# A change to a kernel

A Trainium2 kernel in raw Bass. Each change is traced through the code before it is run; then its result is given, and at the end why.

## The inputs

From the reference program:

~~~python
kernel_name = 'mk_gnn_preln_d2_gnn_r8_ecd1c1'
~~~

The reference program's inputs, by name, type and shape:

~~~text
x: float32 [6250, 128]
src: int32 [100000]
dst: int32 [100000]
edge_attr_10: float32 [100000, 10]
edge_attr_4: float32 [100000, 4]
edge_type_4: int32 [100000]
edge_weight: float32 [100000]
L0_gnn_W1: float32 [4, 128, 128]
L0_gnn_root1: float32 [128, 128]
L0_gnn_b1: float32 [128]
L0_gnn_W2: float32 [4, 128, 128]
L0_gnn_root2: float32 [128, 128]
L0_gnn_b2: float32 [128]
L1_gnn_W_si_0e: float32 [32, 32]
L1_gnn_W_si_1o: float32 [32, 32]
L1_gnn_W_l1_0e: float32 [32, 32]
L1_gnn_W_l1_1o: float32 [32, 32]
L1_gnn_W_fc1: float32 [10, 100]
L1_gnn_W_fc2: float32 [100, 128]
L1_gnn_W_l2_0e: float32 [64, 32]
L1_gnn_W_l2_1o: float32 [64, 32]
~~~

## The kernel

This version passes the check below. Parts that the changes do not touch are left out, as marked.

~~~python
from contextlib import ExitStack
import numpy as np
import concourse.bass as bass
from concourse import mybir
P = 128
N = 6250
E = 100000
F = 128
R = 4
MUL = 32
G4 = 4
NBAS = 10
RN = 100
EPS = 1e-5
ST_TILES = 4
ST_EDGES = ST_TILES * P
BODY = 4
BODY_TILES = BODY * ST_TILES
WINDOW = P
NODE_STS = -(-N // P)
# ... lines 21 to 25 left out
IN_TILES = (FAST_STS + AHEAD) * ST_TILES
# ... lines 27 to 29 left out
NO_NODE = 8191
FAR = 4.0e6
PREP = 4
NODE_BLOCKS = -(-(NODE_STS * P + WINDOW) // (PREP * P)) * PREP
NODES = NODE_BLOCKS * P
PREP_STEPS = NODE_BLOCKS // PREP
OUT_STEPS = (N // P) // PREP
OUT_REST = N - OUT_STEPS * PREP * P
SRC, DST, TYP, EW, SH = 0, 1, 2, 3, 4
# ... lines 39 to 41 left out
def build(nc, d):
    f32, i32 = mybir.dt.float32, mybir.dt.int32
    ALU, ACT, AX = mybir.AluOpType, mybir.ActivationFunctionType, mybir.AxisListType
    IDX = bass.IndirectOffsetOnAxis
    ds = bass.ds
    table_rel = [nc.dram_tensor(f"table_rel{n}", [NODES * R, F], f32).ap() for n in range(2)]
    table_y = nc.dram_tensor("table_y", [NODES, F], f32).ap()
# ... lines 49 to 53 left out
    with ctx:
        def sb(name, shape, dt=f32):
            return ctx.enter_context(nc.sbuf_tensor(name, shape, dt))
        def sem(name):
            return ctx.enter_context(nc.semaphore(name))
# ... lines 59 to 67 stand in the diff
        NBR = sb("NBR", [1, 1], i32)
        MINMAX = sb("MINMAX", [P, 4])
        MMALL = sb("MMALL", [P, 4])
        WST = sb("WST", [ST_P, 4, 2])
        WIDE = sb("WIDE", [1, FAST_STS + 4])
        WREL = sb("WREL", [F, 2, R * F])
        ROOT = sb("ROOT", [F, 2, F])
        BIAS = sb("BIAS", [F, 2])
        BD = sb("BD", [P, 4, F])
        BDN = sb("BDN", [P, 4, F])
        FC1 = sb("FC1", [NBAS, RN])
        FC2 = sb("FC2", [RN, F])
        IDENT = sb("IDENT", [P, P])
        IOTAI = sb("IOTAI", [P, P], i32)
        IOTA = sb("IOTA", [P, P])
        STAGE = sb("STAGE", [P, BODY, ST_TILES], i32)
        GT = sb("GT", [P, BODY_TILES, F])
        OH = sb("OH", [P, 2, ST_TILES, WINDOW])
        GS = sb("GS", [P, 2, ST_TILES, F])
        MSG = sb("MSG", [P, 2, ST_TILES, 2, F])
        DOT = sb("DOT", [P, ST_TILES, 3, MUL])
        DSUM = sb("DSUM", [P, 2, ST_TILES, MUL])
        WBG = sb("WBG", [P, ST_TILES, MUL])
# ... lines 91 to 97 stand in the diff
        def carve(n):
            nonlocal at
            at += n
            return accf[:, at - n:at]
# ... lines 102 to 106 left out
        assert at <= 2 * NODES
        DSTS = accf[0:ST_P, 0:2 * ST_EDGES].rearrange("p (k e) -> p k e", k=2)
        DSTM = accf[0:ST_P, 2 * ST_EDGES:4 * ST_EDGES].rearrange("p (k e) -> p k e", k=2)
        BLKI = sb("BLKI", [P, E_TILES], i32)
        SMALLI = sb("SMALLI", [P, NS], i32)
# ... lines 112 to 116 left out
        s_const = sem("const_ready")
        s_settled = sem("settled")
        s_x = sem("x_loaded")
        s_w = sem("weights_loaded")
        s_bdz = sem("blocks_zeroed")
        s_bd = sem("blocks_loaded")
# ... lines 123 to 130 left out
        s_wst_in = sem("spans_back")
        s_nb = sem("bodies_known")
# ... lines 133 to 143 stand in the diff
        g_lane = sem("lane_counts")
        g_tot = sem("block_totals")
# ... lines 146 to 151 left out
        g_scat = sem("edge_rows_scattered")
        g_free = sem("edge_row_free")
# ... lines 154 to 164 stand in the diff
        msg_done = [sem(f"messages_summed{n}") for n in range(3)]
        add_done = [sem(f"sums_added{n}") for n in range(3)]
# ... lines 167 to 169 left out
        fc1_done = sem("fc1_done")
        relu_done = sem("relu_done")
        fc2_done = sem("fc2_done")
# ... lines 173 to 187 stand in the diff
        def settle(e):
            e.sem_inc(s_settled, 1)
# ... lines 190 to 197 stand in the diff
                             d[f"W{l + 1}"].rearrange("r i o -> i r o")).then_inc(s_w, 16)
                sp.dma_start(ROOT[:, l, :], d[f"root{l + 1}"]).then_inc(s_w, 16)
                sp.dma_start(BIAS[:, l:l + 1], d[f"b{l + 1}"].rearrange("(f o) -> f o", o=1)).then_inc(s_w, 16)
            sp.dma_start(FC1[:, :], d["fc1"]).then_inc(s_w, 16)
            sp.dma_start(FC2[:, :], d["fc2"]).then_inc(s_w, 16)
# ... lines 203 to 207 left out
            sp.dma_start(W0B[:, 0:FAST_STS], w0_d.to_broadcast([P, FAST_STS])).then_inc(s_wst_in, 16)
            sp.dma_start(basis_t[:, 0:IN_TILES * P], d["basis"]).then_inc(s_basis, 16)
            sp.wait_ge(s_bdz, 1)
# ... lines 211 to 218 stand in the diff
            nb = bodies(sp)
            with sp.If(nb > FAST_BODIES):
# ... lines 221 to 224 left out
                with nc.allow_non_contiguous_dma(reason="edges' basis values, one column each"):
                    with sp.Fori(0, E_TILES) as t:
                        sp.wait_ge(g_free, t + 1)
                        sp.dma_start(EROW[:, FIELDS:ROW],
                                     d["basis"][:, ds(t * P, P)].rearrange("k p -> p k")).then_inc(g_basis, 16)
                sp.wait_ge(g_free, E_TILES + 1)
                sp.dma_start(land, rows_d.rearrange("(t p) f -> p t f", p=P)[:, :, 0:FIELDS]).then_inc(g_land, 16)
                with nc.allow_non_contiguous_dma(reason="basis values, transposed"):
                    with sp.Fori(0, ALL_STS) as s:
                        sp.dma_start(basis_t[:, ds(s * ST_EDGES, ST_EDGES)],
                                     rows_d[ds(s * ST_EDGES, ST_EDGES), FIELDS:ROW].rearrange("e k -> k e")
                                     ).then_inc(g_bt, 16)
                        sp.wait_ge(g_bt, s * 16 + 16)
# ... lines 238 to 252 stand in the diff
            for s in range(BODY):
                sp.dma_start(EA[:, s, :], basis_t[:, s * ST_EDGES:(s + 1) * ST_EDGES]).then_inc(ea[s], 16)
            with sp.Fori(0, nb) as i:
                for s in range(BODY):
                    sp.wait_ge(fc1_done, i * BODY + s + 1)
# ... lines 258 to 267 stand in the diff
                sp.wait_ge(ea[s], nb * 16 + 16)
            settle(sp)
        @block.gpsimd
        def _(pool):
            pool.dma_start(DSTS, d["dst_st"]).then_inc(s_dst, 16)
            nc.gpsimd.memset(V[:, :, IN_TILES:ALL_TILES], 0.0).then_inc(s_epad, 1)
            pool.dma_start(V[:, SRC, 0:IN_TILES], d["src"]).then_inc(s_edge, 16)
            pool.dma_start(V[:, DST, 0:IN_TILES], d["dst"]).then_inc(s_edge, 16)
# ... lines 276 to 278 left out
            nc.gpsimd.memset(BD[:, :, :], 0.0).then_inc(s_bdz, 1)
            nc.gpsimd.iota(IOTAI[:, :], [[1, P]], base=0, channel_multiplier=0).then_inc(s_const, 1)
            nc.gpsimd.memset(IDENT[:, :], 0.0).then_inc(s_cstep, 1)
            pool.wait_ge(s_cstep, 1)
            nc.gpsimd.affine_select(out=IDENT[:, :], in_=IDENT[:, :], compare_op=ALU.not_equal, fill=1.0,
                                    base=0, pattern=[[-1, P]], channel_multiplier=1).then_inc(s_const, 1)
# ... lines 285 to 287 left out
            nb = bodies(pool)
            with pool.If(nb > FAST_BODIES):
# ... lines 290 to 297 left out
                pool.sem_inc(g_free, 1)
                with pool.Fori(0, E_TILES) as t:
                    pool.wait_ge(g_row, t + 1)
                    pool.wait_ge(g_basis, t * 16 + 16)
                    settle(pool)
                    pool.indirect_dma_start(out=rows_d, out_offset=IDX(ap=POSI[:, :], axis=0),
                                            in_=EROW[:, :], in_offset=None,
                                            bounds_check=ALL_TILES * P - 1, oob_is_err=False).then_inc(g_scat, 16)
                    pool.wait_ge(g_scat, t * 16 + 16)
# ... lines 307 to 313 stand in the diff
                        settle(pool)
                        for j in range(ST_TILES):
# ... lines 316 to 323 stand in the diff
            def link(ins, s=s_v):
# ... lines 325 to 343 stand in the diff
            link(nc.vector.reduce_max(WIDE[:, FAST_STS:FAST_STS + 1], WIDE[:, 0:FAST_STS], AX.X))
            nc.vector.tensor_scalar(NBR[:, :], WIDE[:, FAST_STS:FAST_STS + 1], float(GEN_BODIES - FAST_BODIES),
                                    float(FAST_BODIES), ALU.mult, ALU.add).then_inc(s_nb, 1)
            v.wait_ge(s_edge, 5 * 16)
            v.wait_ge(s_epad, 1)
# ... lines 349 to 354 stand in the diff
            with v.If(nb > FAST_BODIES):
                def glink(ins):
                    link(ins, g_v)
# ... lines 358 to 364 left out
                with v.Fori(0, NS) as b:
                    nc.vector.tensor_scalar(TMPE, BLK, IOTA[:, ds(b, 1)], None, ALU.is_equal).then_inc(g_v, 1)
                    v.wait_ge(g_v, b * 2 + done + 1)
                    nc.vector.reduce_sum(SMALL[:, 0, ds(b, 1)], TMPE, AX.X).then_inc(g_v, 1)
# ... lines 369 to 389 left out
                with v.Fori(1, NS) as b:
                    nc.vector.scalar_tensor_tensor(W0B[:, :], SLOT[:, :], SMALL[:, cur, ds(b, 1)], W0B[:, :],
                                                   ALU.is_ge, ALU.add).then_inc(g_v, 1)
# ... lines 393 to 397 left out
                with v.Fori(0, E_TILES) as t:
# ... lines 399 to 405 left out
                    nc.vector.tensor_tensor(AT, PS[:, B_OUT, 0:NS], NEXT, ALU.add).then_inc(g_v, 1)
                    v.wait_ge(g_v, t * 4 + done + 1)
                    nc.vector.tensor_tensor(ATHOT, AT, HOT, ALU.mult).then_inc(g_v, 1)
                    v.wait_ge(g_v, t * 4 + done + 2)
                    nc.vector.reduce_sum(POS[:, 0:1], ATHOT, AX.X).then_inc(g_v, 1)
                    nc.vector.tensor_tensor(NEXT, NEXT, PS[:, B_OUT, 64:64 + NS], ALU.add).then_inc(g_v, 1)
                    v.wait_ge(g_v, t * 4 + done + 4)
                    nc.vector.tensor_copy(EROW[:, 0:FIELDS], V[:, :, ds(t, 1)].rearrange("p f o -> p (f o)"))
                    nc.vector.tensor_tensor(POSI[:, :], POS[:, 0:1], POS[:, 1:2], ALU.add).then_inc(g_row, 1)
# ... lines 415 to 419 left out
            nc.vector.tensor_tensor(dst4, dst4, W0B[:, :].unsqueeze(2).to_broadcast([P, ALL_STS, ST_TILES]),
                                    ALU.subtract)
            nc.vector.scalar_tensor_tensor(V[:, TYP, :], V[:, SRC, :], float(R), V[:, TYP, :],
                                           ALU.mult, ALU.add)
            nc.vector.tensor_copy(W0I[:, 1:1 + ALL_STS], W0B[0:1, :])
            link(nc.vector.tensor_tensor(MMALL[:, 2:3], MMALL[:, 0:1], MMALL[:, 1:2], ALU.add))
            link(nc.vector.tensor_scalar(MMALL[:, 2:3], MMALL[:, 2:3], 1e-8, None, ALU.add))
# ... lines 427 to 469 stand in the diff
            def add_sums(n, half, at, bank, k):
                v.wait_ge(msg_done[n], k + 2)
                v.wait_ge(add_done[n], k + 2)
                acc = ACC[:, half, ds(at, WINDOW)] if n < 2 else ACC[:, :, ds(at, WINDOW)]
                cols = WINDOW if n < 2 else 2 * WINDOW
                sums = PS[:, B_OUT + bank, 0:cols]
                if n == 2:
                    sums = sums.rearrange("p (h w) -> p h w", h=2)
                nc.vector.tensor_tensor(acc, acc, sums, ALU.add).then_inc(add_done[n], 1)
            def rgcn(n):
                link(nc.vector.memset(PS[:, B_OUT + 1, :], 0.0))
                with v.Fori(0, nb) as i:
                    v.load(offs, W0I[0:1, ds(i * BODY, BODY)])
                    at = [window_at(s) for s in range(BODY)]
                    for s in range(BODY):
                        k = i * BODY + s
                        v.wait_ge(msg_done[n], k + 1)
                        for j in range(ST_TILES):
                            t = ds(i * BODY_TILES + s * ST_TILES + j, 1)
# ... lines 489 to 497 stand in the diff
                    at = [window_at(s) for s in range(BODY)]
                    for s in range(BODY):
                        k = i * BODY + s
                        t = ds(i * BODY_TILES + s * ST_TILES, ST_TILES)
                        four = [P, ST_TILES, 3, MUL]
                        g = GT[:, s * ST_TILES:(s + 1) * ST_TILES, :].rearrange("p v (g u) -> p v g u", u=MUL)
                        gs = GS[:, s % 2, :, :].rearrange("p v (g u) -> p v g u", u=MUL)
                        w = PS[:, B_W + s % 2, :].rearrange("p (v g u) -> p v g u", v=ST_TILES, u=MUL)
                        msg = MSG[:, s % 2, :, :, :].rearrange("p v h (g u) -> p v h g u", u=MUL)
                        sh1 = V[:, SH + 1:SH + 4, t].rearrange("p m v -> p v m").unsqueeze(3).to_broadcast(four)
                        v.wait_ge(msg_done[2], k + 1)
                        v.wait_ge(prod_done, k + 2)
                        nc.vector.tensor_tensor(OH[:, s % 2, :, :],
                                                IOTA[:, :].unsqueeze(1).to_broadcast([P, ST_TILES, WINDOW]),
# ... lines 512 to 514 left out
                        nc.vector.tensor_tensor(DOT[:, :, :, :], g[:, :, 1:4, :], sh1, ALU.mult).then_inc(d_step, 1)
# ... lines 516 to 519 left out
                        nc.vector.tensor_tensor(DSUM[:, 0, :, :], DOT[:, :, 0, :], DOT[:, :, 1, :], ALU.add
                                                ).then_inc(d_step, 1)
                        nc.vector.tensor_tensor(msg[:, :, 0, 0, :], w[:, :, 0, :], gs[:, :, 0, :], ALU.mult)
                        v.wait_ge(d_step, k * 4 + 3)
                        nc.vector.tensor_tensor(DSUM[:, 1, :, :], DSUM[:, 0, :, :], DOT[:, :, 2, :], ALU.add
                                                ).then_inc(d_step, 1)
                        nc.vector.tensor_tensor(msg[:, :, 1, 1:4, :], w[:, :, 2, :].unsqueeze(2).to_broadcast(four),
                                                gs[:, :, 1:4, :], ALU.mult)
                        nc.vector.tensor_tensor(msg[:, :, 0, 1:4, :], WBG[:, :, :].unsqueeze(2).to_broadcast(four),
                                                sh1, ALU.mult)
                        v.wait_ge(d_step, k * 4 + 4)
                        nc.vector.tensor_tensor(msg[:, :, 1, 0, :], w[:, :, 3, :], DSUM[:, 1, :, :], ALU.mult
                                                ).then_inc(prod_done, 1)
# ... lines 533 to 541 stand in the diff
                                         0.5 * float(2 * MUL) ** -0.5 * 16.0 ** -0.5 * float(RN) ** -0.5,
                                         None, ALU.mult))
            link(nc.vector.tensor_scalar(BD[0:MUL, 3, 0:MUL], BD[0:MUL, 3, 0:MUL], 3.0 ** -0.5, None, ALU.mult))
            nc.vector.tensor_copy(BDN[:, :, 0:MUL], BD[:, :, 0:MUL])
            for m in range(3):
                last = nc.vector.tensor_copy(BDN[:, :, MUL:F].rearrange("p k (u m) -> p k u m", m=3)[:, :, :, m],
                                             BD[:, :, MUL * (m + 1):MUL * (m + 2)])
# ... lines 549 to 634 stand in the diff
                                     scale=float(NBAS) ** -0.5).then_inc(relu_done, 1)
            relu(0, 0)
            with act.Fori(0, nb) as i:
                for s in range(BODY):
# ... lines 639 to 642 left out
                    for j in range(ST_TILES):
                        act.wait_ge(gathered[s * ST_TILES + j], (i + nb * 2 + 1) * 16)
                        last = nc.scalar.activation(GS[:, s % 2, j, :], GT[:, s * ST_TILES + j, :], ACT.Copy,
                                                    scale=V[:, SH, ds(i * BODY_TILES + s * ST_TILES + j, 1)])
                    last.then_inc(gs_done, 1)
                    stage_ahead(2, i, s)
        @block.tensor
# ... lines 650 to 655 stand in the diff
                pe.wait_ge(g_const, 1)
                pe.wait_ge(g_lane, 1)
                nc.tensor.matmul(PS[:, B_OUT, 0:NS], ONES, SMALL[:, 0, :], start=True, stop=True).then_inc(g_tot, 1)
                with pe.Fori(0, E_TILES) as t:
                    pe.wait_ge(g_hot, t + 1)
                    nc.tensor.matmul(PS[:, B_OUT, 0:NS], LOWER, SMALL[:, 4, :], start=True, stop=True)
                    nc.tensor.matmul(PS[:, B_OUT, 64:64 + NS], ONES, SMALL[:, 4, :], start=True,
# ... lines 663 to 702 stand in the diff
                        pe.wait_ge(oh_ready[n], k + 1)
                        pe.wait_ge(add_done[n], k + 2)
                        for j in range(ST_TILES):
                            pe.wait_ge(gathered[s * ST_TILES + j], (i + nb * n + 1) * 16)
# ... lines 707 to 719 stand in the diff
                                 start=True, stop=True).then_inc(fc1_done, 1)
            def fc2(slot):
                for j in range(ST_TILES):
                    last = nc.tensor.matmul(PS[:, B_W + slot, j * F:(j + 1) * F], HR[:, slot, j * P:(j + 1) * P],
                                            FC2[:, :], start=True, stop=True)
                last.then_inc(fc2_done, 1)
            fc1(0, 0, 1)
            fc1(1, 1, 1)
            pe.wait_ge(r_ev[2], PREP_STEPS + 1)
            pe.wait_ge(relu_done, 1)
            fc2(0)
            with pe.Fori(0, nb) as i:
                for s in range(BODY):
# ... lines 733 to 739 left out
                    pe.wait_ge(add_done[2], k + 2)
                    for h in range(2):
                        for j in range(ST_TILES):
                            last = nc.tensor.matmul(PS[:, B_OUT + s % 2, h * WINDOW:(h + 1) * WINDOW],
                                                    MSG[:, s % 2, j, h, :], OH[:, s % 2, j, :],
                                                    start=j == 0, stop=j == ST_TILES - 1)
                    last.then_inc(msg_done[2], 1)
            pe.wait_ge(add_done[2], nb * BODY + 3)
            for i in range(PREP_STEPS):
# ... lines 749 to 755 stand in the diff
def kernel(**a):
# ... lines 757 to 762 left out
    dst = np.pad(a["dst"], (0, IN_TILES * P - E), constant_values=NO_NODE)
    arrays = {
        "x": np.pad(a["x"], ((0, NODES - N), (0, 0))),
        "src": lanes(a["src"]),
        "dst": np.ascontiguousarray(dst.reshape(IN_TILES, P).T),
# ... lines 768 to 786 left out
~~~

## The check

Each version is built for the chip and then run in the instruction-level simulator with its race detector on. The run must end, and the outputs must be finite and agree with the reference within bounds. A version can fail by a data race, a semaphore race, a deadlock, NaN or inf, wrong values, a read of memory that it has not written, or a refusal by the build. The simulator fills memory that was never written with NaN and refuses most reads of bytes that still belong to an earlier tile. The race detector takes semaphore waits and drains, with what follows from them, as order. Queue order serves between TensorE's matmuls and transposes, except in the row-tile case below; on another engine it does not order a compute instruction's write after an earlier compute instruction's read, whatever the distance. It also counts as data races, when nothing orders them, two engines on one PSUM bank and 32-partition quadrant, reads included; two matmuls from different row tiles of one tiling mode into one bank and quadrant; and two Pool instructions in which different Q7 cores both read or both write the same 16 partitions, the cores being counted from each operand's start partition. A wait on an engine's compute instruction covers its earlier compute instructions. Most reads of SBUF or PSUM bytes last written under another tensor's name are refused, padding included.

## Change 1, to the kernel above

~~~diff
--- before.py
+++ after.py
@@ -59,9 +59,14 @@
         X = sb("X", [P, NODE_BLOCKS, F])
         ACC = sb("ACC", [P, 2, NODES])
         accf = ACC[:, :, :].rearrange("p h n -> p (h n)")
-        rows = [ACC[:, h, :].rearrange("p (b f) -> p b f", f=F) for h in range(2)]
-        STAT = sb("STAT", [P, 4, NODE_BLOCKS])
-        TB = sb("TB", [P, PREP, R * F])
+        BN = sb("BN", [P, NODE_BLOCKS, 6])
+        MV = sb("MV", [P, NODE_BLOCKS, 2])
+        DEV = sb("DEV", [P, 2, NODE_BLOCKS])
+        RDEV = sb("RDEV", [P, NODE_BLOCKS])
+        SHIFT = sb("SHIFT", [P, NODE_BLOCKS])
+        RW = sb("RW", [P, 2, PREP, F])
+        HT = sb("HT", [P, 2, PREP * P])
+        TB = sb("TB", [P, 2, PREP, R * F])
         V = sb("V", [P, FIELDS, ALL_TILES])
         W0B = sb("W0B", [P, ALL_STS])
         W0I = sb("W0I", [1, ALL_STS + 4], i32)
@@ -91,7 +96,8 @@
         EA = sb("EA", [NBAS, BODY, ST_EDGES])
         HR = sb("HR", [RN, 2, ST_EDGES])
         PS = ctx.enter_context(nc.psum_tensor("PS", [P, 8, 512], f32))
-        B_OUT, B_HID, B_W, B_TAB = 0, 2, 4, 6
+        B_OUT, B_HID, B_W = 0, 2, 4
+        B_TR, B_UP, B_ROOT, B_TAB, B_FIN = 1, 2, 3, 4, 6
         NS = NODE_STS
         land = accf[:, 0:ALL_TILES * FIELDS].rearrange("p (t f) -> p t f", f=FIELDS)
         at = ALL_TILES * FIELDS
@@ -133,11 +139,13 @@
         s_mm = sem("lane_range")
         s_mmall = sem("weight_range")
         s_edges = sem("edge_fields_ready")
-        s_xc = sem("centred")
-        s_sq = sem("squared")
-        s_var = sem("variance")
-        s_dev = sem("deviation")
-        s_norm = sem("normed")
+        s_bn = [sem(f"statistics{n}") for n in range(2)]
+        s_agg = [sem(f"means{n}") for n in range(2)]
+        s_var = [sem(f"variances{n}") for n in range(2)]
+        s_dev = [sem(f"deviations{n}") for n in range(2)]
+        s_rdev = [sem(f"reciprocals{n}") for n in range(2)]
+        s_stat = [sem(f"scale_and_shift{n}") for n in range(2)]
+        s_norm = [sem(f"rows_normed{n}") for n in range(2)]
         g_v = sem("regroup_chain")
         g_fill = sem("fill_ready")
         g_filled = sem("slots_filled")
@@ -154,11 +162,12 @@
         g_land = sem("fields_back")
         g_bt = sem("basis_back")
         tp_mm = [sem(f"rows_transposed{n}") for n in range(2)]
-        tp_ev = [sem(f"columns_copied{n}") for n in range(2)]
+        ht_ready = [sem(f"columns_ready{n}") for n in range(3)]
         t_mm = [sem(f"table_product{n}") for n in range(3)]
         t_ev = [[sem(f"table_copied{n}_{k}") for k in range(2)] for n in range(3)]
         t_out = [[sem(f"table_stored{n}_{k}") for k in range(2)] for n in range(3)]
-        t_free = [[sem(f"table_slot_free{n}_{k}") for k in range(2)] for n in range(3)]
+        t_free = [sem(f"table_slot_free{n}") for n in range(3)]
+        s_zero = [sem(f"sums_zeroed{h}") for h in range(2)]
         r_mm = [sem(f"root_product{n}") for n in range(3)]
         r_ev = [sem(f"root_copied{n}") for n in range(3)]
         staged = [sem(f"indices_staged{n}") for n in range(3)]
@@ -173,15 +182,16 @@
         gs_done = sem("scaled_rows_ready")
         prod_done = sem("products_done")
         d_step = sem("product_steps")
-        s_relu = sem("layer0_relu")
         x_mm = sem("update_transposed")
         x_ev = sem("update_added")
         f_mm = sem("final_product")
         f_add = sem("final_added")
         s_out = sem("result_stored")
         block = ctx.enter_context(nc.Block())
-        HT = [1, 0, 1]
-        SUMS = [0, 1]
+        def step_cols(i):
+            return ds(i * PREP * P, PREP * P)
+        def step_blocks(i):
+            return ds(i * PREP, PREP)
         def bodies(e):
             e.wait_ge(s_nb, 1)
             return e.value_load(NBR[0:1, 0:1], min_val=FAST_BODIES, max_val=GEN_BODIES)
@@ -190,8 +200,7 @@
         @block.sync
         def _(sp):
             for n in range(3):
-                for k in range(2):
-                    sp.sem_inc(t_free[n][k], 1)
+                sp.sem_inc(t_free[n], 2)
             sp.dma_start(X[:, :, :], d["x"].rearrange("(b p) f -> p b f", p=P)).then_inc(s_x, 16)
             for l in range(2):
                 sp.dma_start(WREL[:, l, :].rearrange("i (r o) -> i r o", r=R),
@@ -211,8 +220,9 @@
             for q in range(G4):
                 r = slice(MUL * q, MUL * q + MUL)
                 k = min(q, 1)
-                sp.dma_start(BD[r, 0, r], d[f"l1_{k}"]).then_inc(s_bd, 16)
-                sp.dma_start(BD[r, 1, r], d[f"si{k}"]).then_inc(s_bd, 16)
+                rx = r if q == 0 else slice(MUL + q - 1, F, 3)
+                sp.dma_start(BD[rx, 0, r], d[f"l1_{k}"]).then_inc(s_bd, 16)
+                sp.dma_start(BD[rx, 1, r], d[f"si{k}"]).then_inc(s_bd, 16)
                 sp.dma_start(BD[r, 2, r], d[f"l2_{k}"][0:MUL, :]).then_inc(s_bd, 16)
                 sp.dma_start(BD[r, 3, r], d[f"l2_{k}"][MUL:2 * MUL, :]).then_inc(s_bd, 16)
             sp.wait_ge(s_basis, 16)
@@ -238,15 +248,16 @@
                         settle(sp)
             def table_out(n, width, dst):
                 dst = dst.rearrange("(c p) f -> p c f", p=P)
-                with sp.Fori(0, PREP_STEPS) as i:
-                    for k in range(2):
-                        for e in range(2):
-                            sp.wait_ge(t_ev[n][e], i * 2 + k + 2)
-                        sp.dma_start(dst[:, ds(i * PREP + 2 * k, 2), :],
-                                     TB[:, 2 * k:2 * k + 2, 0:width]).then_inc(t_out[n][k], 16)
-                    for k in range(2):
-                        sp.wait_ge(t_out[n][k], i * 16 + 16)
-                        sp.sem_inc(t_free[n][k], 1)
+                def store(i, parity):
+                    for e in range(2):
+                        sp.wait_ge(t_ev[n][e], i * 2 + 4)
+                    sp.dma_start(dst[:, step_blocks(i), :], TB[:, parity, :, 0:width]).then_inc(t_out[n][parity], 16)
+                store(0, 0)
+                with sp.Fori(0, PREP_STEPS // 2) as j:
+                    for q in range(2):
+                        store(j * 2 + 1 + q, 1 - q)
+                        sp.wait_ge(t_out[n][q], j * 16 + 16)
+                        sp.sem_inc(t_free[n], 1)
             for n in range(2):
                 table_out(n, R * F, table_rel[n].rearrange("(n r) f -> n (r f)", r=R))
             table_out(2, F, table_y)
@@ -258,10 +269,10 @@
                     sp.dma_start(EA[:, s, :], basis_t[:, ds((i * BODY + BODY + s) * ST_EDGES, ST_EDGES)]
                                  ).then_inc(ea[s], 16)
             with sp.Fori(0, OUT_STEPS) as i:
-                sp.wait_ge(f_add, i + 2)
+                sp.wait_ge(f_add, i + 3)
                 sp.dma_start(d["out"][ds(i * PREP * P, PREP * P), :].rearrange("(c p) f -> p c f", p=P),
                              X[:, ds(i * PREP, PREP), :]).then_inc(s_out, 16)
-            sp.wait_ge(f_add, OUT_STEPS + 2)
+            sp.wait_ge(f_add, OUT_STEPS + 3)
             sp.dma_start(d["out"][OUT_STEPS * PREP * P:N, :], X[0:OUT_REST, OUT_STEPS * PREP, :]).then_inc(s_out, 16)
             sp.wait_ge(s_out, 16 * (OUT_STEPS + 1))
             for s in range(BODY):
@@ -307,7 +318,7 @@
                     pool.sem_inc(g_free, 1)
             def gathers(n, table):
                 for k in range(2):
-                    pool.wait_ge(t_out[n][k], PREP_STEPS * 16)
+                    pool.wait_ge(t_out[n][k], (PREP_STEPS + 1 - k) // 2 * 16)
                 with pool.Fori(0, nb) as i:
                     for s in range(BODY):
                         pool.wait_ge(staged[n], i * BODY + s + 1)
@@ -316,8 +327,13 @@
                             pool.indirect_dma_start(out=GT[:, s * ST_TILES + j, :], out_offset=None, in_=table,
                                                     in_offset=IDX(ap=STAGE[:, s, j:j + 1], axis=0)
                                                     ).then_inc(gathered[s * ST_TILES + j], 16)
-            for n, table in enumerate([*table_rel, table_y]):
-                gathers(n, table)
+            gathers(0, table_rel[0])
+            gathers(1, table_rel[1])
+            pool.wait_ge(ht_ready[1], PREP_STEPS)
+            nc.gpsimd.memset(ACC[:, 0, :], 0.0).then_inc(s_zero[0], 1)
+            pool.wait_ge(x_mm, PREP_STEPS)
+            nc.gpsimd.memset(ACC[:, 1, :], 0.0).then_inc(s_zero[1], 1)
+            gathers(2, table_y)
         @block.vector
         def _(v):
             count = {}
@@ -325,19 +341,45 @@
                 count[s.name] = count.get(s.name, 0) + 1
                 ins.then_inc(s, 1)
                 v.wait_ge(s, count[s.name])
+            def statistics(n, i):
+                for c in range(PREP):
+                    b = ds(i * PREP + c, 1)
+                    last = nc.vector.bn_stats(BN[:, b, :].rearrange("p o k -> p (o k)"),
+                                              X[:, b, :].rearrange("p o f -> p (o f)"))
+                last.then_inc(s_bn[n], 1)
+                v.wait_ge(s_bn[n], i + 1)
+                for c in range(PREP):
+                    b = ds(i * PREP + c, 1)
+                    last = nc.vector.bn_aggr(MV[:, b, :].rearrange("p o k -> p (o k)"),
+                                             BN[:, b, :].rearrange("p o k -> p (o k)"))
+                last.then_inc(s_agg[n], 1)
+                v.wait_ge(s_agg[n], i + 1)
+            def variances(n, blocks):
+                nc.vector.tensor_scalar(DEV[:, 0, blocks], MV[:, blocks, 1], EPS, None, ALU.add
+                                        ).then_inc(s_var[n], 1)
+            def scale_and_shift(n, blocks, i):
+                v.wait_ge(s_dev[n], i + 1)
+                nc.vector.reciprocal(RDEV[:, blocks], DEV[:, 1, blocks]).then_inc(s_rdev[n], 1)
+                v.wait_ge(s_rdev[n], i + 1)
+                nc.vector.scalar_tensor_tensor(SHIFT[:, blocks], MV[:, blocks, 0], -1.0, RDEV[:, blocks],
+                                               ALU.mult, ALU.mult).then_inc(s_stat[n], 1)
             for n in range(3):
-                v.sem_inc(t_ev[n][1], 1)
+                v.sem_inc(t_ev[n][1], 2)
                 v.sem_inc(add_done[n], 2)
-            v.sem_inc(r_ev[2], 1)
+                v.sem_inc(r_ev[n], 1)
             v.sem_inc(x_ev, 1)
             v.sem_inc(prod_done, 2)
-            v.sem_inc(f_add, 1)
+            v.sem_inc(f_add, 2)
             v.wait_ge(s_dst, 16)
             nc.vector.tensor_reduce(WST[:, 0, :], DSTS, AX.X, ALU.min)
             link(nc.vector.scalar_tensor_tensor(DSTM, DSTS, float(N), DSTS, ALU.is_lt, ALU.mult))
             link(nc.vector.reduce_max(WST[:, 1, :], DSTM, AX.X))
             link(nc.vector.tensor_tensor(WST[:, 2, :], WST[:, 1, :], WST[:, 0, :], ALU.subtract))
             nc.vector.tensor_scalar(WST[:, 3, :], WST[:, 2, :], float(WINDOW), None, ALU.is_ge).then_inc(s_wst, 1)
+            v.wait_ge(s_x, 16)
+            with v.Fori(0, PREP_STEPS) as i:
+                statistics(0, i)
+            variances(0, slice(0, NODE_BLOCKS))
             nc.vector.memset(W0B[:, FAST_STS:ALL_STS], 0.0)
             link(nc.vector.memset(W0I[:, :], 0))
             v.wait_ge(s_wst_in, 32)
@@ -349,6 +391,7 @@
             nc.vector.reduce_max(MINMAX[:, 0:1], V[:, EW, 0:E_TILES], AX.X)
             link(nc.vector.tensor_reduce(MINMAX[:, 2:3], V[:, EW, 0:E_TILES], AX.X, ALU.min))
             nc.vector.tensor_scalar(MINMAX[:, 1:2], MINMAX[:, 2:3], -1.0, None, ALU.mult).then_inc(s_mm, 1)
+            scale_and_shift(0, slice(0, NODE_BLOCKS), 0)
             v.wait_ge(s_const, 2)
             link(nc.vector.tensor_copy(IOTA[:, :], IOTAI[:, :]))
             nb = bodies(v)
@@ -427,43 +470,20 @@
             link(nc.vector.reciprocal(MMALL[:, 3:4], MMALL[:, 2:3]))
             nc.vector.tensor_scalar(V[:, EW, :], V[:, EW, :], MMALL[:, 1:2], MMALL[:, 3:4],
                                     ALU.add, ALU.mult).then_inc(s_edges, 1)
-            def layer_norm(n):
-                stat = [STAT[:, k, :] for k in range(4)]
-                wide = [P, NODE_BLOCKS, F]
-                link(nc.vector.reduce_sum(stat[0], X[:, :, :], AX.X))
-                link(nc.vector.tensor_scalar(stat[1], stat[0], 1.0 / F, None, ALU.mult))
-                nc.vector.tensor_tensor(rows[1], X[:, :, :], stat[1].unsqueeze(2).to_broadcast(wide),
-                                        ALU.subtract).then_inc(s_xc, 1)
-                v.wait_ge(s_sq, n + 1)
-                link(nc.vector.reduce_sum(stat[2], rows[0], AX.X))
-                nc.vector.tensor_scalar(stat[3], stat[2], 1.0 / F, EPS, ALU.mult, ALU.add).then_inc(s_var, 1)
-                v.wait_ge(s_dev, n + 1)
-                link(nc.vector.reciprocal(stat[3], stat[0]))
-                if n == 0:
-                    nc.vector.scalar_tensor_tensor(rows[0], rows[1], 0.0, stat[3].unsqueeze(2).to_broadcast(wide),
-                                                   ALU.max, ALU.mult).then_inc(s_norm, 1)
+            def table_copies(n, width, i):
+                for c in (1, 3):
+                    v.wait_ge(t_mm[n], i * PREP + c + 1)
+                    v.wait_ge(t_free[n], i + 1)
+                    nc.vector.tensor_copy(TB[:, ds(i % 2, 1), c, 0:width].rearrange("p o f -> p (o f)"),
+                                          PS[:, B_TAB + c, 0:width]).then_inc(t_ev[n][1], 1)
+                v.wait_ge(r_mm[n], i + 3)
+                if n < 2:
+                    nc.vector.tensor_scalar(ACC[:, n, step_cols(i)], PS[:, B_ROOT, :], BIAS[:, n:n + 1], None,
+                                            ALU.add).then_inc(r_ev[n], 1)
                 else:
-                    nc.vector.scalar_tensor_tensor(rows[0][:, :, 0:MUL], rows[1][:, :, 0:MUL], 0.0,
-                                                   stat[3].unsqueeze(2).to_broadcast([P, NODE_BLOCKS, MUL]),
-                                                   ALU.max, ALU.mult)
-                    for m in range(3):
-                        last = nc.vector.scalar_tensor_tensor(
-                            rows[0][:, :, MUL * (m + 1):MUL * (m + 2)],
-                            rows[1][:, :, MUL:F].rearrange("p b (u m) -> p b u m", m=3)[:, :, :, m], 0.0,
-                            stat[3].unsqueeze(2).to_broadcast([P, NODE_BLOCKS, MUL]), ALU.max, ALU.mult)
-                    last.then_inc(s_norm, 1)
-            def table_copies(n, width):
-                with v.Fori(0, PREP_STEPS) as i:
-                    for k in range(2):
-                        v.wait_ge(t_mm[n], i * PREP + 2 * k + 2)
-                        v.wait_ge(t_free[n][k], i + 1)
-                        nc.vector.tensor_copy(TB[:, 2 * k + 1, 0:width], PS[:, B_TAB + 1, 0:width]
-                                              ).then_inc(t_ev[n][1], 1)
-                    if n == 2:
-                        v.wait_ge(r_mm[n], i + 1)
-                        x4 = X[:, ds(i * PREP, PREP), :]
-                        nc.vector.tensor_tensor(x4, x4, PS[:, B_W, :].rearrange("p (c f) -> p c f", f=F),
-                                                ALU.add).then_inc(r_ev[n], 1)
+                    x4 = X[:, step_blocks(i), :]
+                    nc.vector.tensor_tensor(x4, x4, PS[:, B_ROOT, :].rearrange("p (c f) -> p c f", f=F),
+                                            ALU.add).then_inc(r_ev[n], 1)
             offs = [v.alloc_register(f"window_{s}") for s in range(BODY)]
             def window_at(s):
                 return v.snap(offs[s], min_val=0, max_val=NODES - WINDOW)
@@ -489,9 +509,9 @@
                             last = nc.vector.tensor_scalar(OH[:, s % 2, j, :], IOTA[:, :], V[:, DST, t],
                                                            V[:, EW, t], ALU.is_equal, ALU.mult)
                         last.then_inc(oh_ready[n], 1)
-                        add_sums(n, SUMS[n], at[s], (s + 1) % 2, k)
+                        add_sums(n, n, at[s], (s + 1) % 2, k)
                 v.load([offs[0]], W0I[0:1, ds(nb * BODY, 1)])
-                add_sums(n, SUMS[n], window_at(0), 1, nb * BODY)
+                add_sums(n, n, window_at(0), 1, nb * BODY)
             def conv():
                 with v.Fori(0, nb) as i:
                     v.load(offs, W0I[0:1, ds(i * BODY, BODY)])
@@ -533,9 +553,17 @@
                         add_sums(2, None, at[s], (s + 1) % 2, k)
                 v.load([offs[0]], W0I[0:1, ds(nb * BODY, 1)])
                 add_sums(2, None, window_at(0), 1, nb * BODY)
-            v.wait_ge(s_x, 16)
-            layer_norm(0)
-            table_copies(0, R * F)
+            def columns(i):
+                v.wait_ge(tp_mm[0], i + 3)
+                v.wait_ge(r_mm[0], i + 1)
+                nc.vector.tensor_copy(HT[:, ds(i % 2, 1), :].rearrange("p o f -> p (o f)"), PS[:, B_TR, :]
+                                      ).then_inc(ht_ready[0], 1)
+            v.wait_ge(s_w, 8 * 16)
+            columns(0)
+            with v.Fori(0, PREP_STEPS - 1) as i:
+                columns(i + 1)
+                table_copies(0, R * F, i)
+            table_copies(0, R * F, PREP_STEPS - 1)
             v.wait_ge(s_bd, 16 * 16)
             nc.vector.tensor_scalar(BD[:, 0:2, :], BD[:, 0:2, :], float(MUL) ** -0.5, None, ALU.mult)
             link(nc.vector.tensor_scalar(BD[:, 2:4, :], BD[:, 2:4, :],
@@ -549,86 +577,115 @@
             last.then_inc(s_bdn, 1)
             v.wait_ge(r_ev[0], PREP_STEPS + 1)
             rgcn(0)
-            table_copies(1, R * F)
+            settle(v)
+            with v.Fori(0, PREP_STEPS) as i:
+                table_copies(1, R * F, i)
             v.wait_ge(r_ev[1], PREP_STEPS + 1)
             rgcn(1)
-            v.wait_ge(add_done[1], nb * BODY + 3)
-            settle(v)
-            with v.Fori(0, PREP_STEPS) as i:
+            def update(i):
                 v.wait_ge(x_mm, i + 1)
-                x4 = X[:, ds(i * PREP, PREP), :]
-                nc.vector.tensor_tensor(x4, x4, PS[:, B_HID, :].rearrange("p (c f) -> p c f", f=F),
+                x4 = X[:, step_blocks(i), :]
+                nc.vector.tensor_tensor(x4, x4, PS[:, B_UP, :].rearrange("p (c f) -> p c f", f=F),
                                         ALU.add).then_inc(x_ev, 1)
-            v.wait_ge(x_ev, PREP_STEPS + 1)
-            layer_norm(1)
-            table_copies(2, F)
-            v.wait_ge(r_ev[2], PREP_STEPS + 1)
-            v.wait_ge(t_mm[2], NODE_BLOCKS)
-            nc.vector.memset(PS[:, B_OUT + 1, :], 0.0)
-            link(nc.vector.memset(ACC[:, :, :], 0.0))
+                v.wait_ge(x_ev, i + 2)
+                statistics(1, i)
+                variances(1, step_blocks(i))
+            for i in range(2):
+                update(i)
+                scale_and_shift(1, step_blocks(i), i)
+            with v.Fori(0, PREP_STEPS - 2) as i:
+                update(i + 2)
+                table_copies(2, F, i)
+                scale_and_shift(1, step_blocks(i + 2), i + 2)
+            for i in (PREP_STEPS - 2, PREP_STEPS - 1):
+                table_copies(2, F, i)
+            for h in range(2):
+                v.wait_ge(s_zero[h], 1)
+            link(nc.vector.memset(PS[:, B_OUT + 1, :], 0.0))
             conv()
             with v.Fori(0, PREP_STEPS) as i:
                 v.wait_ge(f_mm, i + 1)
                 x4 = X[:, ds(i * PREP, PREP), :]
-                nc.vector.tensor_tensor(x4, x4, PS[:, B_TAB, :].rearrange("p (c f) -> p c f", f=F),
+                nc.vector.tensor_tensor(x4, x4, PS[:, ds(B_FIN + i % 2, 1), :].rearrange("p o (c f) -> p (o c) f", f=F),
                                         ALU.add).then_inc(f_add, 1)
         @block.scalar
         def _(act):
             for n in range(3):
-                act.sem_inc(t_ev[n][0], 1)
-            for n in range(2):
-                act.sem_inc(tp_ev[n], 1)
-                act.sem_inc(r_ev[n], 1)
-            def squares_and_roots(n):
-                act.wait_ge(s_xc, n + 1)
-                nc.scalar.activation(ACC[:, 0, :], ACC[:, 1, :], ACT.Square).then_inc(s_sq, 1)
-                act.wait_ge(s_var, n + 1)
-                nc.scalar.activation(STAT[:, 0, :], STAT[:, 3, :], ACT.Sqrt).then_inc(s_dev, 1)
-            def columns(n):
-                with act.Fori(0, PREP_STEPS) as i:
-                    act.wait_ge(tp_mm[n], i + 1)
-                    nc.scalar.activation(ACC[:, 1, ds(i * PREP * P, PREP * P)], PS[:, B_HID, :],
-                                         ACT.Copy).then_inc(tp_ev[n], 1)
-            def table_copies(n, width):
-                with act.Fori(0, PREP_STEPS) as i:
-                    for k in range(2):
-                        act.wait_ge(t_mm[n], i * PREP + 2 * k + 1)
-                        act.wait_ge(t_free[n][k], i + 1)
-                        nc.scalar.activation(TB[:, 2 * k, 0:width], PS[:, B_TAB, 0:width], ACT.Copy
-                                             ).then_inc(t_ev[n][0], 1)
-                    if n < 2:
-                        act.wait_ge(r_mm[n], i + 1)
-                        nc.scalar.activation(ACC[:, SUMS[n], ds(i * PREP * P, PREP * P)], PS[:, B_W, :],
-                                             ACT.Identity, bias=BIAS[:, n:n + 1]).then_inc(r_ev[n], 1)
+                act.sem_inc(t_ev[n][0], 2)
+            def roots(n, blocks, i):
+                act.wait_ge(s_var[n], i + 1)
+                nc.scalar.activation(DEV[:, 1, blocks], DEV[:, 0, blocks], ACT.Sqrt).then_inc(s_dev[n], 1)
+            def norms(n, i):
+                act.wait_ge(s_stat[n], i + 1 if n else 1)
+                act.wait_ge(tp_mm[n], i + 1)
+                for c in range(PREP):
+                    b = ds(i * PREP + c, 1)
+                    last = nc.scalar.activation(RW[:, ds(i % 2, 1), c, :].rearrange("p o f -> p (o f)"),
+                                                X[:, b, :].rearrange("p o f -> p (o f)"), ACT.Relu,
+                                                scale=RDEV[:, b], bias=SHIFT[:, b])
+                last.then_inc(s_norm[n], 1)
+            def columns(n, i):
+                act.wait_ge(r_mm[n], i + 1)
+                src = ACC[:, 0, step_cols(i)]
+                if n == 2:
+                    act.wait_ge(tp_mm[1], i + 3)
+                    src = PS[:, B_TR, :]
+                nc.scalar.activation(HT[:, ds(i % 2, 1), :].rearrange("p o f -> p (o f)"), src,
+                                     ACT.Relu if n == 1 else ACT.Copy).then_inc(ht_ready[n], 1)
+            def table_copies(n, width, i):
+                for c in (0, 2):
+                    act.wait_ge(t_mm[n], i * PREP + c + 1)
+                    act.wait_ge(t_free[n], i + 1)
+                    nc.scalar.activation(TB[:, ds(i % 2, 1), c, 0:width].rearrange("p o f -> p (o f)"),
+                                         PS[:, B_TAB + c, 0:width], ACT.Copy).then_inc(t_ev[n][0], 1)
             def stage(n, slot, tiles):
                 field = TYP if n < 2 else SRC
                 nc.scalar.activation(STAGE[:, slot, :], V[:, field, tiles], ACT.Copy).then_inc(staged[n], 1)
             def stage_ahead(n, i, s):
                 act.wait_ge(msg_done[n], i * BODY + s + 2)
                 stage(n, (s + 3) % BODY, ds(i * BODY_TILES + (s + 3) * ST_TILES, ST_TILES))
+            roots(0, slice(0, NODE_BLOCKS), 0)
             nb = bodies(act)
-            squares_and_roots(0)
-            columns(0)
-            act.wait_ge(s_w, 8 * 16)
-            act.wait_ge(s_edges, 1)
             def first_stages(n):
                 if n:
                     act.wait_ge(staged[n - 1], nb * BODY + 3)
                 for s in range(3):
                     stage(n, s, slice(s * ST_TILES, (s + 1) * ST_TILES))
-            for n in range(2):
+            def stages(n):
                 first_stages(n)
-                table_copies(n, R * F)
                 with act.Fori(0, nb) as i:
                     for s in range(BODY):
                         stage_ahead(n, i, s)
-                if n == 0:
-                    act.wait_ge(add_done[0], nb * BODY + 3)
-                    nc.scalar.activation(ACC[:, 0, :], ACC[:, 0, :], ACT.Relu).then_inc(s_relu, 1)
-            squares_and_roots(1)
-            columns(1)
+            norms(0, 0)
+            norms(0, 1)
+            with act.Fori(0, PREP_STEPS - 2) as i:
+                norms(0, i + 2)
+                table_copies(0, R * F, i)
+            for i in (PREP_STEPS - 2, PREP_STEPS - 1):
+                table_copies(0, R * F, i)
+            act.wait_ge(s_edges, 1)
+            stages(0)
+            act.wait_ge(add_done[0], nb * BODY + 3)
+            columns(1, 0)
+            with act.Fori(0, PREP_STEPS - 1) as i:
+                columns(1, i + 1)
+                table_copies(1, R * F, i)
+            table_copies(1, R * F, PREP_STEPS - 1)
+            stages(1)
+            roots(1, step_blocks(0), 0)
+            norms(1, 0)
+            columns(2, 0)
+            roots(1, step_blocks(1), 1)
+            norms(1, 1)
+            with act.Fori(0, PREP_STEPS - 2) as i:
+                roots(1, step_blocks(i + 2), i + 2)
+                columns(2, i + 1)
+                table_copies(2, F, i)
+                norms(1, i + 2)
+            columns(2, PREP_STEPS - 1)
+            for i in (PREP_STEPS - 2, PREP_STEPS - 1):
+                table_copies(2, F, i)
             first_stages(2)
-            table_copies(2, F)
             def relu(slot, k):
                 act.wait_ge(fc1_done, k + 1)
                 nc.scalar.activation(HR[:, slot, :], PS[0:RN, B_HID + slot, :], ACT.Relu,
@@ -650,6 +707,9 @@
         def _(pe):
             for n in range(3):
                 pe.sem_inc(msg_done[n], 2)
+                pe.sem_inc(r_mm[n], 2)
+            for n in range(2):
+                pe.sem_inc(tp_mm[n], 2)
             pe.sem_inc(fc2_done, 2)
             nb = bodies(pe)
             with pe.If(nb > FAST_BODIES):
@@ -663,40 +723,37 @@
                                      stop=True).then_inc(g_rank, 1)
             def cols(b, n=1):
                 return slice(b * P, (b + n) * P)
-            def transposes(bank, half, ready, free):
-                for i in range(PREP_STEPS):
-                    pe.wait_ge(free, i + 1)
-                    for c in range(PREP):
-                        last = nc.tensor.transpose(PS[:, bank, c * P:(c + 1) * P],
-                                                   ACC[:, half, cols(i * PREP + c)], IDENT[:, :])
-                    last.then_inc(ready, 1)
-            def table_products(n):
+            def transposed_rows(n, i):
+                pe.wait_ge(s_norm[n], i + 1)
+                if i:
+                    pe.wait_ge(ht_ready[2 * n], i)
+                for c in range(PREP):
+                    last = nc.tensor.transpose(PS[:, B_TR, c * P:(c + 1) * P], RW[:, i % 2, c, :], IDENT[:, :])
+                last.then_inc(tp_mm[n], 1)
+            def transposed_sums(i):
+                pe.wait_ge(x_ev, i + 1)
+                for c in range(PREP):
+                    last = nc.tensor.transpose(PS[:, B_UP, c * P:(c + 1) * P], ACC[:, 1, cols(i * PREP + c)],
+                                               IDENT[:, :])
+                last.then_inc(x_mm, 1)
+            def table_products(n, i):
                 width = R * F if n < 2 else F
                 rhs = WREL[:, n, :] if n < 2 else BD[:, 0, :]
-                for i in range(PREP_STEPS):
+                pe.wait_ge(ht_ready[n], i + 1)
+                for c in range(PREP):
+                    pe.wait_ge(t_ev[n][c % 2], i * 2 + c // 2 + 1)
+                    nc.tensor.matmul(PS[:, B_TAB + c, 0:width], HT[:, i % 2, cols(c)], rhs,
+                                     start=True, stop=True).then_inc(t_mm[n], 1)
+                pe.wait_ge(r_ev[n], i + 1)
+                if n < 2:
+                    nc.tensor.matmul(PS[:, B_ROOT, :], ROOT[:, n, :], HT[:, i % 2, :],
+                                     start=True, stop=True).then_inc(r_mm[n], 1)
+                else:
                     for c in range(PREP):
-                        pe.wait_ge(t_ev[n][c % 2], i * 2 + c // 2 + 1)
-                        nc.tensor.matmul(PS[:, B_TAB + c % 2, 0:width], ACC[:, HT[n], cols(i * PREP + c)],
-                                         rhs, start=True, stop=True).then_inc(t_mm[n], 1)
-                    pe.wait_ge(r_ev[n], i + 1)
-                    if n < 2:
-                        nc.tensor.matmul(PS[:, B_W, :], ROOT[:, n, :], ACC[:, HT[n], cols(i * PREP, PREP)],
-                                         start=True, stop=True).then_inc(r_mm[n], 1)
-                    else:
-                        for c in range(PREP):
-                            last = nc.tensor.matmul(PS[:, B_W, c * P:(c + 1) * P],
-                                                    ACC[:, HT[n], cols(i * PREP + c)], BDN[:, 1, :],
-                                                    start=True, stop=True)
-                        last.then_inc(r_mm[n], 1)
-            pe.wait_ge(s_const, 2)
-            pe.wait_ge(s_norm, 1)
-            transposes(B_HID, 0, tp_mm[0], tp_ev[0])
-            pe.wait_ge(tp_ev[0], PREP_STEPS + 1)
-            pe.wait_ge(s_w, 8 * 16)
-            for n in range(2):
-                if n == 1:
-                    pe.wait_ge(s_relu, 1)
-                table_products(n)
+                        last = nc.tensor.matmul(PS[:, B_ROOT, c * P:(c + 1) * P], HT[:, i % 2, cols(c)],
+                                                BDN[:, 1, :], start=True, stop=True)
+                    last.then_inc(r_mm[n], 1)
+            def rgcn(n):
                 with pe.Fori(0, nb) as i:
                     for s in range(BODY):
                         k = i * BODY + s
@@ -707,13 +764,28 @@
                             last = nc.tensor.matmul(PS[:, B_OUT + s % 2, 0:WINDOW], GT[:, s * ST_TILES + j, :],
                                                     OH[:, s % 2, j, :], start=j == 0, stop=j == ST_TILES - 1)
                         last.then_inc(msg_done[n], 1)
+            pe.wait_ge(s_const, 2)
+            pe.wait_ge(s_w, 8 * 16)
+            transposed_rows(0, 0)
+            for i in range(PREP_STEPS):
+                if i + 1 < PREP_STEPS:
+                    transposed_rows(0, i + 1)
+                table_products(0, i)
+            rgcn(0)
+            for i in range(PREP_STEPS):
+                table_products(1, i)
+            rgcn(1)
             pe.wait_ge(add_done[1], nb * BODY + 3)
-            transposes(B_HID, 1, x_mm, x_ev)
-            pe.wait_ge(s_norm, 2)
-            transposes(B_HID, 0, tp_mm[1], tp_ev[1])
-            pe.wait_ge(tp_ev[1], PREP_STEPS + 1)
             pe.wait_ge(s_bdn, 1)
-            table_products(2)
+            transposed_sums(0)
+            transposed_sums(1)
+            transposed_rows(1, 0)
+            for i in range(PREP_STEPS):
+                if i + 2 < PREP_STEPS:
+                    transposed_sums(i + 2)
+                if i + 1 < PREP_STEPS:
+                    transposed_rows(1, i + 1)
+                table_products(2, i)
             def fc1(slot, bank, loads):
                 pe.wait_ge(ea[slot], loads * 16)
                 nc.tensor.matmul(PS[0:RN, B_HID + bank, :], FC1[:, :], EA[:, slot, :],
@@ -749,7 +821,7 @@
                 pe.wait_ge(f_add, i + 1)
                 for c in range(PREP):
                     for h in range(2):
-                        last = nc.tensor.matmul(PS[:, B_TAB, c * F:(c + 1) * F],
+                        last = nc.tensor.matmul(PS[:, B_FIN + i % 2, c * F:(c + 1) * F],
                                                 ACC[:, h, cols(i * PREP + c)], BDN[:, 2 + h, :],
                                                 start=h == 0, stop=h == 1)
                 last.then_inc(f_mm, 1)
~~~

### Trace

1. Hunks in order.
 - Buffers: STAT and `rows` go. BN, MV, DEV, RDEV, SHIFT, RW, HT come in; TB gets two parities.
 - Banks: B_TR=1, B_UP=2, B_ROOT=3, B_TAB=4..7, B_FIN=6,7. B_OUT=0, B_HID=2, B_W=4 stay.
 - Semaphores: per-layer statistics semaphores, `ht_ready`, a single `t_free`, `s_zero`.
 - Sync: `t_free` seed of 2, BD rows at stride 3, `table_out` per step, `f_add` thresholds +1.
 - Pool: `t_out` thresholds, two ACC memsets.
 - Vector: bn statistics, `columns`, `table_copies`, `update`, final add over two banks.
 - Scalar: roots, norms, columns, copies, interleaved.
 - Tensor: seeds for `r_mm` and `tp_mm`, interleaved transposes and products, B_FIN.

2. Constants. NODE_STS=49, so NODE_BLOCKS=ceil(6400/512)*4=52, NODES=6656, PREP_STEPS=13, OUT_STEPS=12.

3. `table_out`. `store(0,0)`, then j=0..5 issues steps 1..12, parity alternating. Parity 0 gets 7 stores (112), parity 1 gets 6 (96). Pool waits `(PREP_STEPS + 1 - k) // 2 * 16`, which is 112 and 96. At j=0, q=0 the wait is `t_out[0]>=16` with only store 0 issued on it; store 2 is issued after that wait. So no two DMAs in flight share a count. `store` waits `t_ev >= i*2+4`: seed 2 plus two copies per step. TB slot reuse at step 2 waits `t_free>=3`, which is raised after store 0 has landed. Closed.

4. BD rows. `slice(MUL + q - 1, F, 3)` names 32 rows for q=1,2,3 (32..125, 33..126, 34..127). The stride sits in dim 0 of a DMA; the Trainium skill objects for DMA to partition steps in later dims. Matrices 0 and 1 take rows in the original (u,m) order, matching rows of X that are no longer permuted; matrices 2 and 3 act on grouped sums. The 16 DMAs still meet `s_bd` 256. Values agree.

5. Statistics. bn_stats writes 6 values per block, bn_aggr reads them after `s_bn`, and `variances` reads MV after `s_agg`. Does layer 1 overwrite RDEV or SHIFT while the ACT norms of layer 0 read them? Those norms precede `s_norm[0]`, then PE, then `t_mm` and `r_mm` on Vector. Closed. `Relu(RDEV*x + SHIFT)` equals max(x-mean,0)/deviation.

6. Layer 0 pipeline. `columns(0)` waits `tp_mm[0]>=3` (seed 2 plus the first transpose). PE's transpose i waits `ht_ready[0]>=i`, so B_TR is read before it is rewritten. HT slot 0 is rewritten at i=2 after `r_mm[0]>=3`, that is, root step 0, which covers the earlier table matmuls. RW slot 0 at i=2 waits `tp_mm>=3`. Bank 4 at step 1 waits `t_ev[0][0]>=3`. Engine order: Vector runs columns(1), copies(0), columns(2); PE runs transpose(1), products(0), transpose(2). No cycle. Last: columns(12), copies(11), copies(12).

7. ACC half 0 is now written by Vector during layer 0. The DSTM reader is linked, and linked MMALL operations follow the regroup work, covering earlier Vector reads. Closed.

8. Layer 1. ACT waits `add_done[0]` in full before `columns(1,0)`. Vector's later memset of bank 1 in `rgcn(0)` follows its own read of B_TR, and `ht_ready[0]` plus `r_mm` waits lie between. PE's transposes into bank 1 after `rgcn(1)` wait for `add_done[1] >= nb*BODY+3`. Closed.

9. Layer 2 order. PE: sums(0), sums(1) with `x_ev>=2`, rows(0), then sums(i+2), rows(i+1), products(i). Vector at loop trip 0: update(2), table_copies(2,0), scale(2). ACT: roots(2), columns(2,1), copies(0), norms(2). `norms(1,2)` needs Vector's scale(2), which needs roots(2) and products(2,0); products(2,0) needs `ht_ready[2]>=1` and, ahead of it in PE's queue, sums(2) and rows(1), which need update(1) and norms(1,1). The tail: columns(2,12) needs `tp_mm[1]>=15` (2+13) and `r_mm[2]>=13` (step 10 done), both before products(11). No deadlock.

10. Pool memsets. Half 0 waits `ht_ready[1]>=13`, after ACT's last read. Half 1 waits `x_mm>=13`, after PE's last transpose. Vector waits `s_zero` before conv. Closed.

11. Bank overlap entering conv. `fc1` writes `PS[0:RN, B_HID + bank, :]`, so bank 2 for `fc1(0, 0, 1)` and bank 3 for `fc1(1, 1, 1)`. Bank 2 was B_UP: Vector's update(12) reads it, then `s_var`, roots, `s_dev`, `s_stat`, norms(12) and `s_norm[1]>=13` lead to PE's last `transposed_rows`. Bank 2 closes.

12. Bank 3 is B_ROOT. Its last reader is Vector in `table_copies(2, F, 12)`: `nc.vector.tensor_tensor(x4, x4, PS[:, B_ROOT, :]...).then_inc(r_ev[n], 1)`. With seed 1, that add brings `r_ev[2]` to 14. Inside products(2,12) PE waits only `r_ev[2]>=13`, the add of step 11. PE then runs `fc1(0, 0, 1)`, `fc1(1, 1, 1)`, and only afterwards `pe.wait_ge(r_ev[2], PREP_STEPS + 1)`, the 14. Before the change the root product lived in B_W=4, so that wait, ahead of `fc2`, stood in the right place.

13. Does `fc1`'s other wait cover it? It waits `ea[slot] >= 16`, a DMA issued by SP after `table_out(2)`. SP's last condition from Vector is `t_ev[2][1]>=28`, raised by the c=3 copy of step 12. In `table_copies` the root add comes after that copy, so the chain stops one instruction short. SP's store waits add nothing from Vector later than this. IDENT, BDN and `s_norm` waits are all earlier. So PE's write to bank 3, partitions 0–99, and Vector's read of bank 3 have no order between them. The Trainium skill's PSUM page makes TensorE writing and VectorE reading one bank and quadrant at once a collision.

14. Final product. B_FIN alternates banks 6 and 7; `f_add` seed 2, PE waits i+1, SP waits i+3. Step 2 into bank 6 waits the add of step 0. Closed.

15. Forecast. The counts, pipelines and values hold up elsewhere. The unordered pair in bank 3 exists on every run in terms of waits, even if the EA load usually delays PE, and a detector that accepts only waits should report it when the first bodies of conv begin. A data race is expected.

Verdict before the run: it fails with a data race (chance of passing: 6 in 100).

### Result

The version failed with a data race.

~~~text
PsumBankConflict: PSUM bank conflict (core 0): PE WRITE(PS) and the earlier DVE READ(PS) both use PSUM bank 3, partitions 0-31, and nothing orders them: the earlier instruction is DVE instruction #2384 and engine PE is only synchronized with DVE instructions through #2383.
Prior Instruction I-1948 : DVE TensorTensor wait:S[root_product2]>=15 out=[dt.float32@X_set+6144:[[6656, 128], [1, 512]]] in=[dt.float32@X_set+6144:[[6656, 128], [1, 512]], dt.float32@PS_set+1536:[[4096, 128], [1, 512]]] op=AluOpType.add  update:S[root_copied2]++1
Current Instruction I-3805 :  PE Matmult wait:S[basis_in1]>=16 out=[dt.float32@PS_set+1536:[[4096, 100], [1, 512]]] in=[dt.float32@EA_set+512:[[2048, 10], [1, 512]], dt.float32@FC1_set:[[100, 10], [1, 100]]] start_tensor_calc=True stop_tensor_calc=True tile_size=(32, 128) tile_position=(0, 0)  update:S[fc1_done]++1
~~~

## Trying a fix

Steps 11 to 13 found it: I-1948, waiting `root_product2` at 15, is the step 12 root add; I-3805, waiting `basis_in1` at 16, is `fc1(1, 1, 1)` in bank 3. DVE #2384 is unwaited. A repair must put `r_ev[2]` at 14 before that matmul.

~~~diff
--- before.py
+++ after.py
@@ -797,6 +797,6 @@
                 last.then_inc(fc2_done, 1)
             fc1(0, 0, 1)
+            pe.wait_ge(r_ev[2], PREP_STEPS + 1)
             fc1(1, 1, 1)
-            pe.wait_ge(r_ev[2], PREP_STEPS + 1)
             pe.wait_ge(relu_done, 1)
             fc2(0)
~~~

The count 14 is reached only by the add of step 12, so the read of bank 3 precedes the write by `fc1(1, 1, 1)`. That add needs `r_mm[2]` at 15, raised earlier in PE's queue, so no cycle arises. `fc2(0)` in bank 4 keeps `relu_done`, behind ACT's copies, and later writes to bank 5 keep the moved wait. The remaining risk is a fault later in conv that the stop concealed; it seems small. Chance of passing: 86 in 100.

The patched version passed the check.

The run confirms that one moved wait removes the conflict and that it hid no second fault that the check finds; the patched version was not run on a chip. The patch cures: it gives up only the overlap of `fc1(1, 1, 1)` with Vector's last root add. "A repair must put `r_ev[2]` at 14 before that matmul" is too strong: another free bank for the root product would also serve.

## Why change 1 failed

A matmul into a bank needs an order after the last access of that bank and quadrant by any other engine. The check counts waits and drains for this, and a wait placed behind the write gives no such order. Before the change no table product used bank 3, so the late wait needed to stand only ahead of `fc2`.

The PSUM page of the Trainium skill makes an actual overlap an error in which the reader mostly gets wrong data. The EA load's latency may hide it on a chip; not run.

The trace in hindsight. The forecast of the trace was right, and steps 12 and 13 decided it: the wait for the last add stood too late, and the chain through SP ended one Vector instruction short of it.

Step 7 rests partly on left-out regroup lines, and the message did not settle it. The patched version leaves the lines of steps 3 to 10 and 14 as they were and passes, which bears them out for the check on the inputs that it ran.

To carry over. When a product moves to another PSUM bank, check that its last reader is ordered before the next access by another engine to the new bank and quadrant, and follow any DMA chain to the exact last instruction it covers.
